# Conditional channel mixing followed by a residual top-two mixture of experts

A Trainium2 kernel in raw Bass, and a series of changes to it. Each change is traced through the code, then its result is given.

The kernel mixes channels with weights chosen per batch, gates every token, and adds the halved ReLU outputs of the chosen experts onto a copy of x in out. Seven early tiles of expert 0 run while routing is still going on; later tiles follow a schedule that DVE computes and publishes through s_sched. Pool gathers rows and scatters results with accumulating indirect DMAs, PE multiplies, ACT and DVE split weights and activations into high and low parts, and SP streams weights into raw. Tile n writes o_first while n is below FIRST, and otherwise o_sb[n % 4]. Semaphores order everything: s_zt counts transposed tiles, s_out finished outputs, s_early and s_add landed scatters, and s_gone the source buffers that are free again.

## The inputs

The reference program's inputs, by name, type and shape:

~~~text
x: float32 [64, 64, 1024]
itok_B_0_15: int32 [64]
L0_cond_weights: float32 [16, 64, 64]
L0_ffn_W_gate: float32 [1024, 8]
L0_ffn_b_gate: float32 [8]
L0_ffn_W_e: float32 [8, 1024, 1024]
L0_ffn_b_e: float32 [8, 1024]
~~~

## The kernel

This version passes the check below. Parts that the changes do not touch are left out, as marked.

~~~python
from contextlib import ExitStack
import numpy as np
import concourse.bass as bass
from concourse import mybir
from concourse.alu_op_type import AluOpType as ALU
P = 128
F32, F32R, BF16 = mybir.dt.float32, mybir.dt.float32r, mybir.dt.bfloat16
I32, U32, F16 = mybir.dt.int32, mybir.dt.uint32, mybir.dt.float16
ACTF = mybir.ActivationFunctionType
AX = mybir.AxisListType
BANK = 512
class Chain:
    def __init__(self, eng, sem):
        self.eng, self.sem, self.n = eng, sem, 0
    def __call__(self, ins):
        self.n += 1
        ins.then_inc(self.sem, 1)
        self.eng.wait_ge(self.sem, self.n)
def build(nc, x, itok, cond_w, gate_w, gate_b, exp_w, exp_b, out, y_dram, table):
    B, C, D = x.shape
    NCOND = cond_w.shape[0]
    E, _, H = exp_w.shape
    TOK = B * C
    PAIR = P // C
    KD = D // P
    NH = H // BANK
    NTILE = TOK // P
    G = 4
    NG = NTILE // G
    EARLY = 7
    FIRST = 3
    TPE = TOK // P
    NT = 2 * TOK // P + E - 1 + EARLY
    NL = NT + 7
    COLS = E * TPE
    Q = 4
    R = P // Q
    DQ = D // Q
    NB = D // R
    WARM = 40
    RAW = 4
    HALF = RAW * H
    SURE = 2 * TOK // P
    OS = 4
    x_rows = x.rearrange("b c t -> (b c) t")
    y_parts = y_dram.rearrange("n (q c) -> (n q) c", q=Q)
    w_rows = exp_w.rearrange("e (k p) h -> (e k p) h", p=P)
    with ExitStack() as ctx:
        def sb(name, shape, dt=F32):
            return ctx.enter_context(nc.sbuf_tensor(name, shape, dt))
        def pb(name, shape, dt=F32):
            return ctx.enter_context(nc.psum_tensor(name, shape, dt))
        def sem(name):
            return ctx.enter_context(nc.semaphore(name))
        with ExitStack() as lent:
            def lend(name, shape, dt=F32):
                return lent.enter_context(nc.sbuf_tensor(name, shape, dt))
            lend("w_hi_0", [P, 2 * HALF])
            turned = lend("turned", [P, 2, NB, P])
        w_hi = sb("w_hi", [P, 4 * HALF], F32R)
        with ExitStack() as lent:
            lend("w_lo_0", [P, 2 * HALF])
            wgb = lend("wgb", [P, NB, R])
            wgc = lend("wgc", [P, NB, E])
            LT = lend("LT", [P, P])
            ident = lend("ident", [P, P])
            o_first = lend("o_first", [P, FIRST, D])
            negs = lend("negs", [1, P])
            from_q = lend("from_q", [P, EARLY, Q], U32)
            spread = lend("spread", [P, P])
            spread_a = lend("spread_a", [P, Q, P])
            counts = lend("counts", [P, COLS], F16)
            place_hot = lend("place_hot", [P, 2, Q, P], F16)
            tile_hot = lend("tile_hot", [P, 2, Q, COLS], F16)
        w_lo = sb("w_lo", [P, 4 * HALF], F32R)
        ys = sb("ys", [P, G, D])
        raw = sb("raw", [P, RAW, H])
        rows = sb("rows", [P, G, D])
        a_hi = sb("a_hi", [P, 2, D], F32R)
        a_lo = sb("a_lo", [P, 2, D], F32R)
        bias = sb("bias", [P, 2 * H])
        idx_all = sb("idx_all", [P, Q, COLS], U32)
        idx_row = sb("idx_row", [P, COLS], U32)
        idx_g = sb("idx_g", [P, 2, Q], U32)
        idx_s = sb("idx_s", [P, OS], U32)
        first = sb("first", [P, EARLY], U32)
        first_f = sb("first_f", [P, EARLY])
        first_to = sb("first_to", [P, EARLY], U32)
        behind = sb("behind", [P, EARLY], U32)
        part_q = sb("part_q", [P, 1])
        tile_e = sb("tile_e", [1, NL], I32)
        tile_s = sb("tile_s", [1, NL], I32)
        tile_c = sb("tile_c", [1, NL], I32)
        tiles_n = sb("tiles_n", [1, 1], I32)
        late_n = sb("late_n", [1, 1], I32)
        stack = sb("stack", [P, Q * E])
        toks_i = sb("toks_i", [P, Q * G], I32)
# ... lines 98 to 115 left out
        def small(n):
            at = taken[0]
            taken[0] += n
            assert taken[0] <= H
            return raw[:, 2, at:at + n]
# ... lines 121 to 140 left out
        used = [0]
        def word(n, parts=P):
            at = used[0]
            used[0] += n
            return words[0:parts, at:at + n]
# ... lines 146 to 191 left out
        STORES = range(NTILE - G, NTILE)
        left = range(0, NTILE - G, 2)
        SPLITS = {5: 0, 7: 1, 10: 2, 13: 3, 16: 4, 19: 5, 23: 6, 26: 7}
        GATE = {G * g + 5: g for g in range(NG - 1)}
        UNSTACK = {G * g + 6: g for g in range(NG - 1)}
        RANKS = {G * g + 8: g for g in range(NG - 2)}
        TABLE = {G * g + 9: g for g in range(NG - 2)}
        PART = {G * t + 10: t for t in range(NG - 2)}
        SHARE = {G * t + 11: t for t in range(NG - 2)}
        HIGH = G * G * P
        def tile(i, c):
            return i * 4 + c, i * 2 + c // 2, c % 4
        def turns(t):
            n, half, m = t
            return half - (2 if m % 2 else 3)
        def out_of(t):
            n, half, m = t
            return o_first[:, n, :] if isinstance(n, int) and n < FIRST else o_sb[m]
        def guard(eng):
            n = eng.value_load(tiles_n[0:1, 0:1], min_val=SURE, max_val=NT)
            def there(t, do):
                with eng.If(n > t):
                    do()
            return there
        def always(t, do):
            do()
        with nc.Block() as block:
            @block.sync
            def _(sp):
                def load(n):
                    sp.dma_start(rows[:, n % G, :], x_rows[n * P:(n + 1) * P, :]).then_inc(s_xin[n % G], 16)
                def store(n):
                    sp.wait_ge(s_xin[n % G], n // G * 16 + 16)
                    sp.dma_start(out[n * P:(n + 1) * P, :], rows[:, n % G, :]).then_inc(s_xout[n % G], 16)
                def load_bias(e):
                    sp.dma_start(bias[:, bass.ds((e % 2) * H, H)],
                                 exp_b[bass.ds(e, 1), :].rearrange("o h -> (o h)").partition_broadcast(P)
                                 ).then_inc(s_bias, 16)
                def load_chunk(e, k):
                    sp.dma_start(raw[:, k % RAW, :], w_rows[bass.ds(e * D + k * P, P), :]).then_inc(s_raw[k % RAW], 16)
                def copy(c):
                    if c >= 2:
                        sp.wait_ge(s_copy[c % 2], c // 2 * 16)
                    at = slice(left[c] * P, (left[c] + 2) * P)
                    sp.dma_start(out[at, :].rearrange("(o r) d -> r o d", o=2),
                                 x_rows[at, :].rearrange("(o r) d -> r o d", o=2)).then_inc(s_copy[c % 2], 16)
                sp.dma_start(cond, itok).then_inc(s_cw, 16)
                for i in range(PAIR):
                    sp.dma_start(cw[C * i:C * (i + 1), :, :], cond_w.rearrange("n c d -> c n d")).then_inc(s_cw, 16)
                for n in range(G):
                    load(n)
                for a in range(Q):
                    sp.dma_start(gb[:, a * E:(a + 1) * E], gate_b.rearrange("(o e) -> o e", o=1)).then_inc(s_gb, 16)
                for n in range(NTILE):
                    if n in STORES:
                        store(n)
                    else:
                        sp.wait_ge(s_y, n + 1)
                        load(n + G)
                copy(0)
                copy(1)
                sp.dma_start(out[TOK:TOK + P, :], x_rows[0:P, :]).then_inc(s_pad, 16)
                sp.wait_ge(s_split, KD)
                load_bias(0)
                for c in range(2, len(left)):
                    copy(c)
                sp.wait_ge(s_alo, EARLY)
                sp.wait_ge(s_bias, 16)
                load_bias(1)
                sp.wait_ge(s_zt, EARLY)
                sp.wait_ge(s_sched, 1)
                sp.wait_ge(s_bd, NTILE * PAIR)
                for k in range(RAW):
                    load_chunk(1, k)
                for t in range(EARLY):
                    sp.wait_ge(s_early[t], 16)
                    sp.sem_inc(s_gone, 1)
                for k in range(RAW, KD):
                    sp.wait_ge(s_split, KD + k - RAW + 1)
                    load_chunk(1, k)
                with sp.Fori(2, E, 1) as e:
                    for k in range(KD):
                        sp.wait_ge(s_split, e * KD + (k - RAW + 1))
                        sp.sem_inc(s_sp, 1)
                        load_chunk(e, k)
                    sp.wait_ge(s_split, e * KD + 1)
                    sp.sem_inc(s_sp, 1)
                    load_bias(e)
                sp.wait_ge(s_bias, 16 * E)
            @block.gpsimd
            def _(pool):
                own = Chain(pool, s_clr)
                own(nc.gpsimd.memset(ident[:, :], 0.0))
                nc.gpsimd.memset(ones, 1.0)
                own(nc.gpsimd.memset(ones_f, 1.0))
                nc.gpsimd.affine_select(out=ident[:, :], in_=ident[:, :], compare_op=ALU.not_equal, fill=1.0,
                                        base=0, pattern=[[-1, P]], channel_multiplier=1)
                own(nc.gpsimd.affine_select(out=before, in_=ones_f, compare_op=ALU.is_gt, fill=0.0,
                                            base=0, pattern=[[1, P]], channel_multiplier=-1))
                nc.gpsimd.iota(rev_i[:, :], pattern=[[-1, E]], base=E, channel_multiplier=0)
                nc.gpsimd.iota(short_i[:, :], pattern=[[0, 1]], base=0, channel_multiplier=1)
# ... lines 293 to 299 left out
                def load_first(k):
                    if k < RAW:
                        pool.wait_ge(s_y, 2 * k + 1)
                    if k == 2:
                        pool.wait_ge(s_const, 3)
                    if k == 3:
                        pool.wait_ge(s_spare, 16)
                    if k >= RAW:
                        pool.wait_ge(s_split, k - RAW + 1)
                    pool.dma_start(chunk[k % RAW], w_rows[k * P:(k + 1) * P, :]).then_inc(s_raw0[k % RAW], 16)
                def split_first(k):
                    pool.wait_ge(s_hi, k + 1)
                    nc.gpsimd.tensor_tensor(w_lo[:, k * H:(k + 1) * H], chunk[k % RAW], w_hi[:, k * H:(k + 1) * H],
                                            ALU.subtract).then_inc(s_split, 1)
                def early(t):
                    if t < 2:
                        pool.wait_ge(s_split, RAW + t + 1)
                    else:
                        pool.wait_ge(s_zt, t - 1)
                    for s in range(G):
                        pool.wait_ge(s_yout[s], 16 * (t + 1))
                    pool.wait_ge(s_from, t + 1)
                    for a in range(Q):
                        pool.indirect_dma_start(
                            out=fetched[t % 2][:, a * DQ:(a + 1) * DQ], out_offset=None,
                            in_=y_parts[0:(1 + (t + 1) * G * P) * Q, :],
                            in_offset=bass.IndirectOffsetOnAxis(ap=from_q[:, t, a:a + 1], axis=0)
                            ).then_inc(s_yx[t % 2], 16)
                def gather(t):
                    n, half, m = t
                    slot = m % 2
                    c = pool.value_load(tile_c[0:1, bass.ds(n, 1)], min_val=0, max_val=COLS - 1)
                    nc.gpsimd.tensor_copy(idx_g[:, slot, :].unsqueeze(2), idx_all[:, :, bass.ds(c, 1)]).then_inc(s_ixg, 1)
                    pool.wait_ge(s_ixg, n - (EARLY - 1))
                    pool.sem_inc(s_step, 1)
                    for a in range(Q):
                        pool.indirect_dma_start(
                            out=rows[:, slot, a * DQ:(a + 1) * DQ], out_offset=None, in_=y_parts[0:(1 + TOK) * Q, :],
                            in_offset=bass.IndirectOffsetOnAxis(ap=idx_g[:, slot, a:a + 1], axis=0)
                            ).then_inc(s_yg[slot], 16)
                def regather(t):
                    pool.wait_ge(s_zt, t[0] - 1)
                    gather(t)
                def scatter_early(t):
                    pool.wait_ge(s_out, t + 1)
                    pool.wait_ge(s_to, 1)
                    pool.indirect_dma_start(
                        out=out, out_offset=bass.IndirectOffsetOnAxis(ap=first_to[:, t:t + 1], axis=0),
                        in_=out_of(tile(0, t)), in_offset=None, compute_op=ALU.add).then_inc(s_early[t], 16)
                def scatter(t):
                    n, half, m = t
                    if isinstance(n, int) and n == EARLY:
                        for i in range(EARLY):
                            pool.wait_ge(s_early[i], 16)
                    else:
                        pool.wait_ge(s_add, (n - EARLY) * 16)
                        pool.sem_inc(s_gone, 1)
                    c = pool.value_load(tile_c[0:1, bass.ds(n, 1)], min_val=0, max_val=COLS - 1)
                    nc.gpsimd.tensor_copy(idx_s[:, m:m + 1], idx_row[:, bass.ds(c, 1)]).then_inc(s_ixs, 1)
                    pool.wait_ge(s_ixs, n - (EARLY - 1))
                    pool.wait_ge(s_out, n + 1)
                    pool.sem_inc(s_step, 1)
                    pool.indirect_dma_start(
                        out=out, out_offset=bass.IndirectOffsetOnAxis(ap=idx_s[:, m:m + 1], axis=0),
                        in_=o_sb[m], in_offset=None, compute_op=ALU.add).then_inc(s_add, 16)
                for k in range(RAW):
                    load_first(k)
                for k in range(RAW):
                    split_first(k)
                    load_first(RAW + k)
                split_first(4)
                early(0)
# ... lines 372 to 374 left out
                split_first(7)
                for t in range(2, EARLY):
                    early(t)
                for s in range(2):
                    pool.wait_ge(s_xout[s], 16 * (len(STORES) // G))
                for s in range(G):
                    pool.wait_ge(s_yout[s], 16 * NG)
                pool.wait_ge(s_idx, 1)
                gather(tile(0, EARLY))
                gather(tile(0, EARLY + 1))
                for j in range(2):
                    pool.wait_ge(s_copy[j], (len(left) + 1 - j) // 2 * 16)
                for s in range(2, G):
                    pool.wait_ge(s_xout[s], 16 * (len(STORES) // G))
                pool.wait_ge(s_pad, 16)
                for t in range(4):
                    scatter_early(t)
                regather(tile(0, 9))
                scatter_early(4)
                regather(tile(0, 10))
                scatter_early(5)
                regather(tile(0, 11))
                scatter_early(6)
                pool.wait_ge(s_idx, 2)
                scatter(tile(0, 7))
                with pool.Fori(2, (SURE - 4) // 4, 1) as i:
                    for c in range(4):
                        regather(tile(i, c + 4))
                        scatter(tile(i, c))
                there = guard(pool)
                with pool.Fori((SURE - 4) // 4, (NT + 3) // 4, 1) as i:
                    for c in range(4):
                        there(i * 4 + c + 4, lambda: regather(tile(i, c + 4)))
                        there(i * 4 + c, lambda: scatter(tile(i, c)))
                pool.wait_ge(s_add, pool.value_load(late_n[0:1, 0:1], min_val=SURE - EARLY, max_val=NT - EARLY) * 16)
            @block.tensor
            def _(pe):
# ... lines 412 to 443 left out
                def share(t):
                    pe.wait_ge(s_part, t + 1)
                    pe.wait_ge(s_LT, min(t + 2, NG))
                    nc.tensor.matmul(psG[:, from_at], spread[:, :], parted, start=True, stop=True
                                     ).then_inc(s_spread, 1)
                def unstack(g):
                    pe.wait_ge(s_LT, g + 1)
                    if g:
                        pe.wait_ge(s_rr, g)
                    nc.tensor.matmul(psR[:, sums_at], LT[:, :], stack[:, :], start=True, stop=False)
                    nc.tensor.matmul(psR[:, sums_at], ones_f[0:1, :], gb, start=False, stop=True).then_inc(s_u, 1)
                def fill(g):
                    if 0 < g <= EARLY:
                        pe.wait_ge(s_part, g)
                    for r in range(2):
                        for a in range(Q):
                            c = r * Q + a
                            pe.wait_ge(s_hot, 2 * (2 * Q * g + c + 1))
                            last = nc.tensor.matmul(psT[:, g // G, :], place_hot[:, r, a, :], tile_hot[:, r, a, :],
                                                    start=(g % G == 0 and c == 0), stop=(g % G == G - 1 and c == 2 * Q - 1),
                                                    skip_group_check=True)
                    last.then_inc(s_tab, 1)
                def fill_all():
                    pe.wait_ge(s_over, 1)
                    pe.wait_ge(s_from, EARLY)
                    for a in range(Q):
                        last = nc.tensor.matmul((psG, psX)[a // 2][:, (a % 2) * COLS:(a % 2 + 1) * COLS],
                                                spread_a[:, a, :], slot_tok, start=True, stop=True,
                                                skip_group_check=True)
                    last.then_inc(s_all, 1)
                def ranks(g):
# ... lines 475 to 485 left out
                    nc.tensor.matmul(psR[:, total_at], ones, seen[:, (g + 1) % 2, :], start=True, stop=True
                                     ).then_inc(s_rank, 1)
                def products(t, ps, e, slot, ks=range(KD), hooks={}):
                    n, half, m = t
                    p = m % 2
                    for k in ks:
                        if k in hooks:
                            hooks[k]()
                        if k == RAW:
                            pe.wait_ge(s_split, (e + 1) * KD)
                        for a, ws in ((a_hi, (w_hi, w_lo)), (a_lo, (w_hi,))):
                            for w in ws:
# ... lines 498 to 503 left out
                    if ks[-1] == KD - 1:
                        last.then_inc(s_mm, 1)
                def early_products(t, ks=range(KD), hooks={}):
                    if ks[0] == 0:
                        pe.wait_ge(s_alo, t + 1)
                        pe.wait_ge(s_split, RAW)
                        if t >= 2:
                            pe.wait_ge(s_bo, t - 1)
                        else:
                            pe.wait_ge(s_yc, NTILE - 1 + t)
                    products(tile(0, t), psO[t % 2], 0, 0, ks, hooks)
                def all_products(t):
                    n, half, m = t
                    e = pe.value_load(tile_e[0:1, bass.ds(n, 1)], min_val=0, max_val=E - 1)
                    slot = pe.snap((e % 2) * (2 * HALF))
                    pe.wait_ge(s_alo, n + 1)
                    pe.wait_ge(s_split, e * KD + RAW)
                    pe.wait_ge(s_bo, n - 1)
                    products(t, psO[m % 2], e, slot)
# ... lines 523 to 562 left out
            def _(act):
                for q in range(Q):
                    act.dma_start(wgc[0:R, q * KD:(q + 1) * KD, :],
                                  gate_w.rearrange("(k q i) e -> q i k e", k=KD, q=Q)[q]).then_inc(s_gw, 16)
                act.wait_ge(s_bd0, 1)
                nc.scalar.activation(warm[:, :], warm[:, :], ACTF.Relu)
                act.wait_ge(s_cw, 16 * (PAIR + 1))
                regs = [act.alloc_register(f"cond{i}") for i in range(G * PAIR)]
                def conditions(g):
                    act.load(regs, cond[0:1, g * (G * PAIR):(g + 1) * (G * PAIR)])
                def diagonal(s):
                    for i in range(PAIR):
                        c = act.snap(regs[s * PAIR + i], min_val=0, max_val=NCOND - 1)
                        at = slice(C * i, C * (i + 1))
                        nc.scalar.copy(wc[at, s, :],
                                       cw[at, bass.ds(c, 1), :].rearrange("p o c -> p (o c)")).then_inc(s_bd, 1)
                def y_out(n):
                    s = n % G
                    act.wait_ge(s_y, n + 1)
                    if n >= G:
                        act.wait_ge(s_yout[s], n // G * 16)
                        act.wait_ge(s_turn, n - G + 1)
                    nc.scalar.copy(ys[:, s, :].rearrange("p (q k j) -> p q k j", q=Q, k=KD),
                                   psO[n % 2][:, :].rearrange("p (k q j) -> p q k j", q=Q, k=KD)).then_inc(s_yc, 1)
                    act.wait_ge(s_yc, n + 1)
                    act.dma_start(y_dram[1 + n * P:1 + (n + 1) * P, :], ys[:, s, :]).then_inc(s_yout[s], 16)
                def logits_out(g):
                    act.wait_ge(s_g, g + 1)
                    if g:
                        act.wait_ge(s_u, g)
                    nc.scalar.copy(LT[:, :], psG[:, 0:P]).then_inc(s_LT, 1)
                def split_first(k):
                    act.wait_ge(s_raw0[k % RAW], (k // RAW + 1) * 16)
                    nc.scalar.copy(w_hi[:, k * H:(k + 1) * H], chunk[k % RAW]).then_inc(s_hi, 1)
                def split_hi(h):
                    for k in range(RAW):
                        at = ((h + 2) % 4) * HALF + k * H
                        act.wait_ge(s_raw[k], h * 16 + 16)
                        nc.scalar.copy(w_hi[:, bass.ds(at, H)], raw[:, k, :]).then_inc(s_hi, 1)
                def relu(t):
                    n, half, m = t
                    act.wait_ge(s_bo, n + 1)
                    nc.scalar.activation(out_of(t), out_of(t), ACTF.Relu, scale=0.5).then_inc(s_out, 1)
                def early_hi(t):
                    act.wait_ge(s_zt, t + 1)
                    if t >= 2:
                        act.wait_ge(s_mm, t - 1)
                    nc.scalar.copy(a_hi[:, t % 2, :], early_t).then_inc(s_ahi, 1)
                def parts(t):
                    n, half, m = t
                    act.wait_ge(s_zt, n + 1)
                    act.wait_ge(s_mm, n - 1)
                    nc.scalar.copy(a_hi[:, m % 2, :], ys[:, m % 2, :]).then_inc(s_ahi, 1)
# ... lines 616 to 649 left out
                def split_to(target):
                    with act.While(lambda: act.snap(reg) < target):
                        split_hi(act.snap(reg))
                        act.reg_add(reg, reg, 1)
                def needed(n):
                    e = act.value_load(tile_e[0:1, bass.ds(n, 1)], min_val=0, max_val=E - 1)
                    split_to(act.snap(e * 2))
                def ahead(n):
                    to = act.value_load(tile_s[0:1, bass.ds(n, 1)], min_val=0, max_val=2 * E)
                    with act.If(act.snap(reg) < to):
                        split_hi(act.snap(reg))
                        act.reg_add(reg, reg, 1)
                def step(i, c, run):
                    v = i * 4 + c
                    run(v, lambda: parts(tile(i, c)))
                    run(v - 1, lambda: (needed(v - 1), relu(tile(i, c - 1))))
                    run(v, lambda: ahead(v))
                act.wait_ge(s_sched, 1)
                parts(tile(0, EARLY))
                relu(tile(0, EARLY - 1))
                ahead(EARLY)
                with act.Fori(2, SURE // 4, 1) as i:
                    for c in range(4):
                        step(i, c, always)
                there = guard(act)
                with act.Fori(SURE // 4, (NT + 4) // 4, 1) as i:
                    for c in range(4):
                        step(i, c, there)
                split_to(2 * (E - 1))
            @block.vector
            def _(dve):
                own = Chain(dve, s_dve)
                V = nc.vector
                V.memset(warm[:, :], 0.0).then_inc(s_bd0, 1)
                V.memset(wgb[:, :, :], 0.0)
                V.memset(negs[:, :], -1.0)
                own(V.memset(seen[:, :, :], 0.0))
                dve.wait_ge(s_const, 1)
                V.tensor_copy(it_f, it_i)
                own(V.tensor_scalar(short_i[:, :], short_i[:, :], 5, None, ALU.logical_shift_right))
                own(V.tensor_copy(part_q[:, :], short_i[:, :]))
                own(V.tensor_copy(rev[:, :], rev_i[:, :]))
                own(V.tensor_scalar(less, rev[0:1, :].unsqueeze(1).to_broadcast([1, Q, E]), float(TPE * P),
                                    -float(E * TPE * P), ALU.mult, ALU.add))
                own(V.tensor_tensor(stack[:, :], ident[:, 0:R], ident[:, R:2 * R], ALU.add))
                for j in range(2, Q):
                    own(V.tensor_tensor(stack[:, :], stack[:, :], ident[:, j * R:(j + 1) * R], ALU.add))
                own(V.tensor_copy(spread[:, :].rearrange("p (a i) -> p a i", a=Q), stack[:, :].unsqueeze(1).to_broadcast([P, Q, R])))
                own(V.tensor_reduce(quarter, ident[:, :].rearrange("p (a i) -> p a i", a=Q), AX.X, ALU.add))
# ... lines 699 to 707 left out
                GE = [P, Q, E]
                revb = rev[:, :].unsqueeze(1).to_broadcast(GE)
                def turn_tokens(n):
                    s, g = n % G, n // G
                    dve.wait_ge(s_yc, n + 1)
                    if g >= 2:
                        dve.wait_ge(s_g, g - 1)
                    V.transpose(turned[:, g % 2, :, s * R:(s + 1) * R],
                                ys[:, s, :].rearrange("p (b i) -> p b i", i=R)).then_inc(s_turn, 1)
                def gate_blocks():
                    dve.wait_ge(s_gw, Q * 16)
                    dve.wait_ge(s_gr, (Q - 1) * 16)
                    for a in range(Q):
                        at = slice(a * R, (a + 1) * R)
                        own(V.tensor_copy(wgb[at, :, a * E:(a + 1) * E], wgc[at, :, :]))
                    dve.sem_inc(s_wg, 1)
                def split_lo(h):
                    for k in range(RAW):
                        at = ((h + 2) % 4) * HALF + k * H
                        dve.wait_ge(s_hi, (h + 2) * RAW + (k + 1))
                        V.tensor_tensor(w_lo[:, bass.ds(at, H)], raw[:, k, :], w_hi[:, bass.ds(at, H)],
                                        ALU.subtract).then_inc(s_split, 1)
                def choose(g):
                    dve.wait_ge(s_u, g + 1)
# ... lines 732 to 745 left out
                def slots(g):
# ... lines 747 to 762 left out
                    for r in range(2):
                        for a in range(Q):
                            n = g % G * Q + a
                            V.tensor_scalar(place_hot[:, r, a, :], counts[:, 0:P], in_tile[:, r, a:a + 1],
                                            toks[:, n:n + 1], ALU.is_equal, ALU.mult).then_inc(s_hot, 1)
                            V.tensor_scalar(tile_hot[:, r, a, :], counts[:, :], of_tile[:, r, a:a + 1], None,
                                            ALU.is_equal).then_inc(s_hot, 1)
                def schedule():
                    own(V.tensor_scalar(cnt_f[:, :], psR[0:1, total_at], P - 1, None, ALU.add))
                    own(V.tensor_tensor(cnt_f[:, 0:1], cnt_f[:, 0:1], less[:, 0, 0:1], ALU.subtract))
                    own(V.tensor_copy(cnt_i[:, :], cnt_f[:, :]))
                    own(V.tensor_scalar(ntile_i[:, :], cnt_i[:, :], 7, None, ALU.logical_shift_right))
                    V.tensor_copy(ntile[:, :], ntile_i[:, :])
                    own(V.memset(prefix[:, :, :], 0.0))
                    own(V.tensor_copy(prefix[:, 0, E:2 * E], ntile[:, :]))
                    dist, side = 1, 0
                    while dist < E:
                        own(V.tensor_tensor(prefix[:, 1 - side, E:2 * E], prefix[:, side, E:2 * E],
                                            prefix[:, side, E - dist:2 * E - dist], ALU.add))
                        dist, side = dist * 2, 1 - side
                    base = prefix[:, side, E - 1:2 * E]
                    V.tensor_copy(tiles_n[:, :], base[:, E:E + 1])
                    V.tensor_scalar(late_n[:, :], base[:, E:E + 1], -float(EARLY), None, ALU.add)
                    own(V.tensor_scalar(jump[:, :], ntile[:, :], -1.0, TPE, ALU.mult, ALU.add))
                    SH = [1, NL, E - 1]
                    own(V.tensor_tensor(ge, it_f.unsqueeze(2).to_broadcast(SH),
                                        base[:, 1:E].unsqueeze(1).to_broadcast(SH), ALU.is_ge))
                    own(V.tensor_reduce(sums[:, 0, :], ge, AX.X, ALU.add))
                    own(V.tensor_tensor(ge, ge, jump[:, 0:E - 1].unsqueeze(1).to_broadcast(SH), ALU.mult))
                    own(V.tensor_reduce(sums[:, 1, :], ge, AX.X, ALU.add))
                    V.tensor_copy(tile_e[:, :], sums[:, 0, :])
                    V.tensor_tensor(tile_c[:, :], sums[:, 1, :], it_f, ALU.add)
                    own(V.tensor_scalar(halves, sums[:, 0, :], 1.0, E - 1, ALU.add, ALU.min))
                    own(V.tensor_scalar(tile_s[:, :], halves, 2.0, None, ALU.mult))
                    dve.sem_inc(s_sched, 1)
                def part(t):
                    dve.wait_ge(s_tab, t + 1)
                    if t < G:
                        own(V.tensor_copy(first_f[:, t:t + 1], psT[:, 0, t:t + 1]))
                    else:
                        own(V.tensor_copy(both.unsqueeze(2), psT[:, :, t:t + 1]))
                        own(V.tensor_scalar(first_f[:, t:t + 1], both[:, 1:2], 0.0, float(HIGH), ALU.is_gt, ALU.mult))
                        own(V.scalar_tensor_tensor(first_f[:, t:t + 1], both[:, 1:2], first_f[:, t:t + 1], both[:, 0:1],
                                                   ALU.add, ALU.add))
# ... lines 807 to 810 left out
                def read_from(t):
                    dve.wait_ge(s_spread, t + 1)
                    own(V.tensor_scalar(from_q[:, t, :], psG[:, from_at], float(Q), part_q[:, :], ALU.mult, ALU.add))
                    dve.sem_inc(s_from, 1)
                def read_all():
                    dve.wait_ge(s_tab, NG)
                    dve.wait_ge(s_yout[0], 16 * NG)
                    own(V.tensor_scalar(slot_high, psT[:, 1, :], 0.0, float(HIGH), ALU.is_gt, ALU.mult))
                    own(V.tensor_tensor(slot_high, slot_high, psT[:, 1, :], ALU.add))
                    own(V.tensor_tensor(slot_tok, slot_high, psT[:, 0, :], ALU.add))
                    dve.sem_inc(s_over, 1)
                def to_out(to, tok, src, empty):
                    own(V.tensor_scalar(src, tok, float(P - 1), None, ALU.add))
                    own(V.tensor_scalar(empty, src, 1, P // 2, ALU.logical_shift_right, ALU.bitwise_and))
                    own(V.scalar_tensor_tensor(src, empty, P // 2, src, ALU.bitwise_xor, ALU.bitwise_xor))
                    own(V.tensor_scalar(empty, src, float(P), empty_to[:, :], ALU.is_lt, ALU.mult))
                    own(V.scalar_tensor_tensor(to, src, -float(P), empty, ALU.add, ALU.add))
                def finish(t, e):
                    n, half, m = t
                    dve.wait_ge(s_bias, e * 16 + 16)
                    dve.wait_ge(s_mm, n + 1)
                    V.tensor_tensor(out_of(t), psO[m % 2][:, :], bias[:, bass.ds((e % 2) * H, H)], ALU.add).then_inc(s_bo, 1)
                def finish_early(t):
                    if t >= FIRST and t % OS < 2:
                        dve.wait_ge(s_xout[t % OS + 2], 16 * (len(STORES) // G))
                    elif t >= FIRST:
                        dve.wait_ge(s_yout[t % OS], 16 * NG)
                    finish(tile(0, t), 0)
                def turn_early(t):
                    dve.wait_ge(s_yx[t % 2], (t // 2 + 1) * (Q * 16))
                    if t:
                        dve.wait_ge(s_alo, t)
                    else:
                        dve.wait_ge(s_split, KD)
                    V.transpose(early_t.rearrange("p (k a i) -> p k a i", k=KD, a=Q),
                                fetched[t % 2].rearrange("p (a k j) -> p k a j", k=KD, a=Q)).then_inc(s_zt, 1)
                def early_lo(t):
                    dve.wait_ge(s_ahi, t + 1)
                    V.tensor_tensor(a_lo[:, t % 2, :], early_t, a_hi[:, t % 2, :], ALU.subtract).then_inc(s_alo, 1)
                def turn_rows(t):
                    n, half, m = t
                    p = m % 2
                    dve.wait_ge(s_yg[p], turns(t) * (Q * 16))
                    V.transpose(ys[:, p, :].rearrange("p (k a i) -> p k a i", k=KD, a=Q),
                                rows[:, p, :].rearrange("p (a k j) -> p k a j", k=KD, a=Q)).then_inc(s_zt, 1)
                def returned(t):
                    dve.wait_ge(s_alo, t[0] - 1)
                    turn_rows(t)
                def parts(t):
                    n, half, m = t
                    p = m % 2
                    dve.wait_ge(s_ahi, n + 1)
                    V.tensor_tensor(a_lo[:, p, :], ys[:, p, :], a_hi[:, p, :], ALU.subtract).then_inc(s_alo, 1)
                def first_out(lo, hi):
                    to_out(first_to[:, lo:hi], first_f[:, lo:hi], first[:, lo:hi], behind[:, lo:hi])
                    dve.sem_inc(s_to, 1)
# ... lines 867 to 916 left out
                def split_to(target):
                    with dve.While(lambda: dve.snap(reg) < target):
                        split_lo(dve.snap(reg))
                        dve.reg_add(reg, reg, 1)
                def needed(n):
                    e = dve.value_load(tile_e[0:1, bass.ds(n, 1)], min_val=0, max_val=E - 1)
                    split_to(dve.snap(e * 2))
                    return e
                def ahead(n):
                    to = dve.value_load(tile_s[0:1, bass.ds(n, 1)], min_val=0, max_val=2 * E)
                    with dve.If(dve.snap(reg) < to):
                        split_lo(dve.snap(reg))
                        dve.reg_add(reg, reg, 1)
                def finish_last(t):
                    e = needed(t[0])
                    dve.wait_ge(s_gone, t[0] - (OS - 1))
                    finish(t, e)
                def step(i, c, run):
                    v = i * 4 + c
                    run(v, lambda: parts(tile(i, c)))
                    run(v + 1, lambda: returned(tile(i, c + 1)))
                    run(v - 1, lambda: finish_last(tile(i, c - 1)))
                    run(v, lambda: ahead(v))
                turn_rows(tile(0, EARLY))
                parts(tile(0, EARLY))
                turn_rows(tile(0, EARLY + 1))
                finish_early(EARLY - 1)
                dve.wait_ge(s_gone, FIRST)
                ahead(EARLY)
                with dve.Fori(2, SURE // 4 - 1, 1) as i:
                    for c in range(4):
                        step(i, c, always)
                there = guard(dve)
                with dve.Fori(SURE // 4 - 1, (NT + 4) // 4, 1) as i:
                    for c in range(4):
                        step(i, c, there)
                split_to(2 * (E - 1))
_INS = ["x", "itok_B_0_15", "L0_cond_weights", "L0_ffn_W_gate", "L0_ffn_b_gate", "L0_ffn_W_e", "L0_ffn_b_e"]
def kernel(**inputs):
    import numpy as _np
    import concourse.bacc as _bacc
    from concourse import mybir as _mybir
    from concourse.bass_utils import run_bass_kernel_spmd as _run
    nc = _bacc.Bacc("TRN2", target_bir_lowering=False, num_devices=1)
    arrays, aps = {}, []
    for name in _INS:
        a = _np.ascontiguousarray(inputs[name])
        if name == "itok_B_0_15":
            a = a.reshape(1, -1)
        arrays[f"in_{name}"] = a
        aps.append(nc.dram_tensor(f"in_{name}", a.shape, _mybir.dt.from_np(a.dtype), kind="ExternalInput").ap())
    batches, channels, features = arrays["in_x"].shape
    experts = arrays["in_L0_ffn_W_e"].shape[0]
    tokens = batches * channels
    out = nc.dram_tensor("out", (tokens + P, features), F32, kind="ExternalOutput").ap()
    y_dram = nc.dram_tensor("y_rows", (tokens + P, features), F32).ap()
    table = nc.dram_tensor("slot_table", (experts * tokens, 1), U32).ap()
    build(nc, *aps, out, y_dram, table)
    r = _run(nc, [arrays], core_ids=[0])
    return r.results[0]["out"][:tokens].reshape(batches, channels, features)
~~~

## The check

Each version is built for the chip and then run in the instruction-level simulator with its race detector on. The run must end, and the outputs must be finite and agree with the reference within bounds. A version can fail by a data race (a PSUM bank conflict among them), a semaphore race, a deadlock, NaN or inf, wrong values, a read of memory that it has not written, or a refusal by the build. The simulator fills memory that was never written with NaN and refuses most reads of bytes that still belong to an earlier tile.

## Change 1, to the kernel above

This one passes the check and is taken as given; a later change starts from it.

~~~diff
--- before.py
+++ after.py
@@ -28,7 +28,7 @@
     G = 4
     NG = NTILE // G
     EARLY = 7
-    FIRST = 3
+    FIRST = 4
     TPE = TOK // P
     NT = 2 * TOK // P + E - 1 + EARLY
     NL = NT + 7
@@ -64,15 +64,16 @@
             wgc = lend("wgc", [P, NB, E])
             LT = lend("LT", [P, P])
             ident = lend("ident", [P, P])
-            o_first = lend("o_first", [P, FIRST, D])
             negs = lend("negs", [1, P])
-            from_q = lend("from_q", [P, EARLY, Q], U32)
             spread = lend("spread", [P, P])
             spread_a = lend("spread_a", [P, Q, P])
             counts = lend("counts", [P, COLS], F16)
             place_hot = lend("place_hot", [P, 2, Q, P], F16)
             tile_hot = lend("tile_hot", [P, 2, Q, COLS], F16)
+            lend("w_lo_2", [P, HALF - (NB * R + NB * E + 3 * P + P + Q * P + COLS // 2 + Q * P + Q * COLS)])
+            o_first = lend("o_first", [P, FIRST, D])
         w_lo = sb("w_lo", [P, 4 * HALF], F32R)
+        from_q = sb("from_q", [P, EARLY, Q], U32)
         ys = sb("ys", [P, G, D])
         raw = sb("raw", [P, RAW, H])
         rows = sb("rows", [P, G, D])
@@ -261,13 +262,9 @@
                 sp.wait_ge(s_zt, EARLY)
                 sp.wait_ge(s_sched, 1)
                 sp.wait_ge(s_bd, NTILE * PAIR)
-                for k in range(RAW):
-                    load_chunk(1, k)
-                for t in range(EARLY):
-                    sp.wait_ge(s_early[t], 16)
-                    sp.sem_inc(s_gone, 1)
-                for k in range(RAW, KD):
-                    sp.wait_ge(s_split, KD + k - RAW + 1)
+                for k in range(KD):
+                    if k >= RAW:
+                        sp.wait_ge(s_split, KD + k - RAW + 1)
                     load_chunk(1, k)
                 with sp.Fori(2, E, 1) as e:
                     for k in range(KD):
@@ -341,6 +338,9 @@
                     pool.wait_ge(s_zt, t[0] - 1)
                     gather(t)
                 def scatter_early(t):
+                    if t:
+                        pool.wait_ge(s_early[t - 1], 16)
+                        pool.sem_inc(s_gone, 1)
                     pool.wait_ge(s_out, t + 1)
                     pool.wait_ge(s_to, 1)
                     pool.indirect_dma_start(
@@ -349,11 +349,10 @@
                 def scatter(t):
                     n, half, m = t
                     if isinstance(n, int) and n == EARLY:
-                        for i in range(EARLY):
-                            pool.wait_ge(s_early[i], 16)
+                        pool.wait_ge(s_early[EARLY - 1], 16)
                     else:
                         pool.wait_ge(s_add, (n - EARLY) * 16)
-                        pool.sem_inc(s_gone, 1)
+                    pool.sem_inc(s_gone, 1)
                     c = pool.value_load(tile_c[0:1, bass.ds(n, 1)], min_val=0, max_val=COLS - 1)
                     nc.gpsimd.tensor_copy(idx_s[:, m:m + 1], idx_row[:, bass.ds(c, 1)]).then_inc(s_ixs, 1)
                     pool.wait_ge(s_ixs, n - (EARLY - 1))
@@ -666,15 +665,16 @@
                     run(v, lambda: ahead(v))
                 act.wait_ge(s_sched, 1)
                 parts(tile(0, EARLY))
+                ahead(EARLY)
                 relu(tile(0, EARLY - 1))
-                ahead(EARLY)
-                with act.Fori(2, SURE // 4, 1) as i:
+                step(2, 0, always)
+                with act.Fori(2, SURE // 4 - 1, 1) as i:
                     for c in range(4):
-                        step(i, c, always)
+                        step(i, c + 1, always)
                 there = guard(act)
-                with act.Fori(SURE // 4, (NT + 4) // 4, 1) as i:
+                with act.Fori(SURE // 4 - 1, (NT + 4) // 4, 1) as i:
                     for c in range(4):
-                        step(i, c, there)
+                        step(i, c + 1, there)
                 split_to(2 * (E - 1))
             @block.vector
             def _(dve):
@@ -939,17 +939,22 @@
                     run(v, lambda: ahead(v))
                 turn_rows(tile(0, EARLY))
                 parts(tile(0, EARLY))
+                ahead(EARLY)
                 turn_rows(tile(0, EARLY + 1))
                 finish_early(EARLY - 1)
+                parts(tile(0, EARLY + 1))
+                returned(tile(0, EARLY + 2))
                 dve.wait_ge(s_gone, FIRST)
-                ahead(EARLY)
+                dve.wait_ge(s_yout[3], 16 * NG)
+                finish_last(tile(0, EARLY))
+                ahead(EARLY + 1)
                 with dve.Fori(2, SURE // 4 - 1, 1) as i:
                     for c in range(4):
-                        step(i, c, always)
+                        step(i, c + 1, always)
                 there = guard(dve)
                 with dve.Fori(SURE // 4 - 1, (NT + 4) // 4, 1) as i:
                     for c in range(4):
-                        step(i, c, there)
+                        step(i, c + 1, there)
                 split_to(2 * (E - 1))
 _INS = ["x", "itok_B_0_15", "L0_cond_weights", "L0_ffn_W_gate", "L0_ffn_b_gate", "L0_ffn_W_e", "L0_ffn_b_e"]
 def kernel(**inputs):
~~~

## Change 2, on top of change 1

This one passes the check and is taken as given; some later changes start from it.

~~~diff
--- before.py
+++ after.py
@@ -349,10 +349,11 @@
                 def scatter(t):
                     n, half, m = t
                     if isinstance(n, int) and n == EARLY:
-                        pool.wait_ge(s_early[EARLY - 1], 16)
+                        for i in range(EARLY):
+                            pool.wait_ge(s_early[i], 16)
                     else:
                         pool.wait_ge(s_add, (n - EARLY) * 16)
-                    pool.sem_inc(s_gone, 1)
+                        pool.sem_inc(s_gone, 1)
                     c = pool.value_load(tile_c[0:1, bass.ds(n, 1)], min_val=0, max_val=COLS - 1)
                     nc.gpsimd.tensor_copy(idx_s[:, m:m + 1], idx_row[:, bass.ds(c, 1)]).then_inc(s_ixs, 1)
                     pool.wait_ge(s_ixs, n - (EARLY - 1))
@@ -386,13 +387,15 @@
                 for s in range(2, G):
                     pool.wait_ge(s_xout[s], 16 * (len(STORES) // G))
                 pool.wait_ge(s_pad, 16)
-                for t in range(4):
-                    scatter_early(t)
+                scatter_early(0)
                 regather(tile(0, 9))
+                scatter_early(1)
+                regather(tile(0, 10))
+                scatter_early(2)
+                scatter_early(3)
+                regather(tile(0, 11))
                 scatter_early(4)
-                regather(tile(0, 10))
                 scatter_early(5)
-                regather(tile(0, 11))
                 scatter_early(6)
                 pool.wait_ge(s_idx, 2)
                 scatter(tile(0, 7))
@@ -944,7 +947,6 @@
                 finish_early(EARLY - 1)
                 parts(tile(0, EARLY + 1))
                 returned(tile(0, EARLY + 2))
-                dve.wait_ge(s_gone, FIRST)
                 dve.wait_ge(s_yout[3], 16 * NG)
                 finish_last(tile(0, EARLY))
                 ahead(EARLY + 1)
~~~

## Change 3, on top of change 2

~~~diff
--- before.py
+++ after.py
@@ -349,11 +349,10 @@
                 def scatter(t):
                     n, half, m = t
                     if isinstance(n, int) and n == EARLY:
-                        for i in range(EARLY):
-                            pool.wait_ge(s_early[i], 16)
+                        pool.wait_ge(s_early[EARLY - 1], 16)
                     else:
                         pool.wait_ge(s_add, (n - EARLY) * 16)
-                        pool.sem_inc(s_gone, 1)
+                    pool.sem_inc(s_gone, 1)
                     c = pool.value_load(tile_c[0:1, bass.ds(n, 1)], min_val=0, max_val=COLS - 1)
                     nc.gpsimd.tensor_copy(idx_s[:, m:m + 1], idx_row[:, bass.ds(c, 1)]).then_inc(s_ixs, 1)
                     pool.wait_ge(s_ixs, n - (EARLY - 1))
~~~

The change makes the first late scatter wait on s_early[EARLY - 1] alone and increment s_gone as the later scatters do. Two things are to be checked: whether that one wait implies that all earlier early scatters have landed, and whether s_gone never exceeds the number of scatters whose source buffers are free for finish_last.

In the version it starts from, `scatter_early(t)` for t = 1 to 6 begins with `pool.wait_ge(s_early[t - 1], 16)`. Pool therefore cannot issue early scatter 6 until scatters 0 to 5 have each reached their full 16. The remaining `pool.wait_ge(s_early[EARLY - 1], 16)` covers scatter 6 itself, so the one wait stands for all seven before `scatter(tile(0, 7))` adds into `out`.

Only Pool increments s_gone. The six increments in `scatter_early` leave it at 6 with scatters 0 to 5 landed; the new one in the first late scatter makes it 7, after `s_early[6]`. For n of 8 or more, `scatter` waits for s_add at (n-7)*16, which is scatters 7 to n-1, and then makes s_gone n. A count of n thus always means scatters 0 to n-1 have landed. `finish_last(n)` waits for n-3, so for n of 8 or more scatter n-4, the last reader of `o_sb[n % 4]`, is done; with FIRST at 4, tile 7 is the first to write `o_sb[3]`. From 7 on each count now comes one step sooner than before, and the counts up to 6 come where they did, so no DVE wait needs a later Pool step than it already did.

Verdict: it passes the check.

Result: the version passed the check.

## Change 4, to the kernel above

~~~diff
--- before.py
+++ after.py
@@ -929,7 +929,7 @@
                         dve.reg_add(reg, reg, 1)
                 def finish_last(t):
                     e = needed(t[0])
-                    dve.wait_ge(s_gone, t[0] - (OS - 1))
+                    dve.wait_ge(s_add, (t[0] - (OS - 1)) * 16)
                     finish(t, e)
                 def step(i, c, run):
                     v = i * 4 + c
@@ -941,7 +941,7 @@
                 parts(tile(0, EARLY))
                 turn_rows(tile(0, EARLY + 1))
                 finish_early(EARLY - 1)
-                dve.wait_ge(s_gone, FIRST)
+                dve.wait_ge(s_add, FIRST * 16)
                 ahead(EARLY)
                 with dve.Fori(2, SURE // 4 - 1, 1) as i:
                     for c in range(4):
~~~

The change replaces DVE's two waits on s_gone, in finish_last and before ahead(EARLY), by waits on s_add scaled by 16. Two things are to be checked: whether s_add can reach FIRST * 16 through scatters that need nothing from DVE beyond that wait, and whether the s_add count in finish_last corresponds to the scatter that last read the same o_sb buffer.

s_add is incremented only in `scatter`, 16 per late tile starting with tile 7. `FIRST * 16` is 48, the landing of scatters 7, 8 and 9. Before DVE's wait, s_zt is 9: seven early tiles, `turn_rows(tile(0, EARLY))` and `turn_rows(tile(0, EARLY + 1))`. Pool's order up to its first late scatter includes `regather(tile(0, 9))`, `regather(tile(0, 10))` and `regather(tile(0, 11))`, which wait for s_zt 8, 9 and 10.

The first two pass. The tenth transpose is `returned` of tile 9, inside DVE's first `step`, after the wait. So Pool stands at `regather(tile(0, 11))` with s_zt at 9, `scatter(tile(0, 7))` is never issued, s_add stays 0, and DVE never leaves its wait for 48. The circle is closed.

The count in `finish_last` is wrong as well. Tile 7 would await s_add 64, which is scatters 7 to 10, although scatter 7 itself needs tile 7 finished; the early scatters that free its buffer are not in s_add at all. DVE never gets there, because the wait before `ahead(EARLY)` comes first.

Verdict: it deadlocks.

Result: the version deadlocked.

~~~text
DeadlockException: Deadlock detected!
simulate(): machine quiescent with 6 timeline(s) still parked — deadlock:
  Core 0: PL waits for DVE, DVE waits for PL.
  The program has branches, so an instruction said to be still to come may never run.
  Core 0: PL is stuck at I-639 (TensorLoad, kernel.py:331): s_zt (Sem166) is 9 and must be >= 10. DVE I-7562 (StreamTranspose, kernel.py:854) would add 1, but comes 24 instructions after I-7472, where DVE is stuck; 7 more instructions would add to it.
  Core 0: DVE is stuck at I-7472 (TensorLoad, kernel.py:926): s_add (Sem172) is 0 and must be >= 48. PL I-698 (DMACopy, kernel.py:362) would add 16, but comes 28 instructions after I-639, where PL is stuck; 8 more instructions would add to it.
[cut]
~~~

## Change 5, on top of change 2

~~~diff
--- before.py
+++ after.py
@@ -266,6 +266,9 @@
                     if k >= RAW:
                         sp.wait_ge(s_split, KD + k - RAW + 1)
                     load_chunk(1, k)
+                for t in range(EARLY):
+                    sp.wait_ge(s_early[t], 16)
+                    sp.sem_inc(s_gone, 1)
                 with sp.Fori(2, E, 1) as e:
                     for k in range(KD):
                         sp.wait_ge(s_split, e * KD + (k - RAW + 1))
@@ -349,8 +352,7 @@
                 def scatter(t):
                     n, half, m = t
                     if isinstance(n, int) and n == EARLY:
-                        for i in range(EARLY):
-                            pool.wait_ge(s_early[i], 16)
+                        pool.wait_ge(s_early[EARLY - 1], 16)
                     else:
                         pool.wait_ge(s_add, (n - EARLY) * 16)
                         pool.sem_inc(s_gone, 1)
~~~

The change adds a loop on SP that increments s_gone after each s_early, and reduces the first late scatter's waits to s_early[EARLY - 1]. Two things are to be checked: whether s_gone, with the increments in scatter_early and on SP, counts each finished scatter no more than once, and whether s_early[EARLY - 1] implies that all early scatters have landed.

In the version it starts from, `scatter_early(t)` for t = 1 to 6 runs `pool.sem_inc(s_gone, 1)` after `s_early[t - 1]` reaches 16. The new SP loop adds one more after each of `s_early[0]` to `s_early[6]`. That makes 13 increments for seven scatters, from two engines, and no Pool increment waits for one of SP's. SP can run its loop early: its chunk loads need s_split 9 to 12, which DVE's `ahead(EARLY)` supplies.

`finish_last(tile(0, EARLY))` waits for s_gone at 7 - 3 = 4, meant as scatters 0 to 3. With only scatters 0 and 1 landed, SP can have added two and Pool two. Which increments satisfy the wait depends on timing, so Pool's and SP's updates race for it. DVE may then go on to `split_lo(1)`, which overwrites `o_first` slots 2 and 3 before they are scattered; that damage lies behind the wait, so the race on s_gone is met first.

The second place holds: `pool.wait_ge(s_early[t - 1], 16)` chains the early scatters, and `s_early[EARLY - 1]` covers all seven.

Verdict: it fails with a semaphore race.

Result: the version failed with a semaphore race.

~~~text
SemaphoreRace: Pool (I-627) increments semaphore 161:s_gone from 5 to 6 and is not ordered after DVE (I-9955)'s wait for it >= 4, which can be met by SP (I-175) (incremented it to 2), SP (I-177) (incremented it to 3) and also by SP (I-175) (incremented it to 2) and this update: on hardware the wait may pass after either.
~~~

## Change 6, on top of change 2

~~~diff
--- before.py
+++ after.py
@@ -349,11 +349,10 @@
                 def scatter(t):
                     n, half, m = t
                     if isinstance(n, int) and n == EARLY:
-                        for i in range(EARLY):
-                            pool.wait_ge(s_early[i], 16)
+                        pool.wait_ge(s_early[EARLY - 1], 16)
                     else:
                         pool.wait_ge(s_add, (n - EARLY) * 16)
-                        pool.sem_inc(s_gone, 1)
+                    pool.sem_inc(s_gone, 1)
                     c = pool.value_load(tile_c[0:1, bass.ds(n, 1)], min_val=0, max_val=COLS - 1)
                     nc.gpsimd.tensor_copy(idx_s[:, m:m + 1], idx_row[:, bass.ds(c, 1)]).then_inc(s_ixs, 1)
                     pool.wait_ge(s_ixs, n - (EARLY - 1))
@@ -947,6 +946,7 @@
                 finish_early(EARLY - 1)
                 parts(tile(0, EARLY + 1))
                 returned(tile(0, EARLY + 2))
+                dve.wait_ge(s_gone, FIRST)
                 dve.wait_ge(s_yout[3], 16 * NG)
                 finish_last(tile(0, EARLY))
                 ahead(EARLY + 1)
~~~

The change makes the first late scatter wait on s_early[EARLY - 1] alone and increment s_gone, and adds a DVE wait for s_gone to reach FIRST before finish_last(tile(0, EARLY)). Two things are to be checked: whether Pool can raise s_gone to FIRST without DVE passing that wait, and whether s_gone equals the number of scatters known to be finished.

DVE's added wait needs s_gone at FIRST = 4, which Pool reaches at the head of `scatter_early(4)`. In Pool's order `regather` of tiles 9, 10 and 11 comes before it, waiting for s_zt 8, 9 and 10. DVE supplies them ahead of its wait: `turn_rows(tile(0, EARLY))`, `turn_rows(tile(0, EARLY + 1))` and `returned(tile(0, EARLY + 2))`. The last reads rows gathered by `regather(tile(0, 9))`, which needs s_zt 8. Scatters 0 to 3 need s_out up to 4, from early tiles, so no Pool step up to count 4 depends on the wait.

Pool alone increments s_gone. In `scatter_early(t)`, t = 1 to 6, the increment follows `pool.wait_ge(s_early[t - 1], 16)`, so count t means scatters 0 to t-1 have landed. The first late scatter waits for `s_early[EARLY - 1]` and makes it 7; the chain already covered scatters 0 to 5. `scatter(n)` from 8 on waits for s_add (n-7)*16 and makes it n. `finish_last(n)` at n-3 therefore finds scatter n-4 landed, and count 4 frees every `o_first` slot before half 1 is split.

Verdict: it passes the check.

Result: the version passed the check.

## Change 7, to the kernel above

~~~diff
--- before.py
+++ after.py
@@ -341,6 +341,8 @@
                     pool.wait_ge(s_zt, t[0] - 1)
                     gather(t)
                 def scatter_early(t):
+                    if t:
+                        pool.wait_ge(s_early[t - 1], 16)
                     pool.wait_ge(s_out, t + 1)
                     pool.wait_ge(s_to, 1)
                     pool.indirect_dma_start(
@@ -349,8 +351,7 @@
                 def scatter(t):
                     n, half, m = t
                     if isinstance(n, int) and n == EARLY:
-                        for i in range(EARLY):
-                            pool.wait_ge(s_early[i], 16)
+                        pool.wait_ge(s_early[EARLY - 1], 16)
                     else:
                         pool.wait_ge(s_add, (n - EARLY) * 16)
                         pool.sem_inc(s_gone, 1)
@@ -387,13 +388,15 @@
                 for s in range(2, G):
                     pool.wait_ge(s_xout[s], 16 * (len(STORES) // G))
                 pool.wait_ge(s_pad, 16)
-                for t in range(4):
-                    scatter_early(t)
+                scatter_early(0)
                 regather(tile(0, 9))
+                scatter_early(1)
+                scatter_early(2)
+                scatter_early(3)
+                regather(tile(0, 10))
                 scatter_early(4)
-                regather(tile(0, 10))
+                regather(tile(0, 11))
                 scatter_early(5)
-                regather(tile(0, 11))
                 scatter_early(6)
                 pool.wait_ge(s_idx, 2)
                 scatter(tile(0, 7))
~~~

The change makes each scatter_early wait for the one before, leaves the first late scatter one s_early wait, and interleaves the early scatters differently with the regather calls. Two things are to be checked: whether each regather's s_zt wait can be met given the s_gone counts DVE needs first, and whether s_early[EARLY - 1] implies that every early scatter has landed.

DVE waits for `s_gone` at FIRST = 3 with s_zt at 9, after transposing tiles 7 and 8. SP supplies 3 once `s_early[0]` to `s_early[2]` reach 16; the one `regather` that Pool has ahead of those scatters is `regather(tile(0, 9))`, needing s_zt 8. `regather(tile(0, 10))` needs 9, also present. `regather(tile(0, 11))` needs 10, which `returned` of tile 9 gives in DVE's first `step`, reachable once s_gone is 3. That step's `finish_last` needs 4, from scatter 3, issued before `regather(tile(0, 10))`. SP loads chunks 4 to 7 only after `s_early[6]`; DVE's next `ahead` needs them, but by then s_zt is 10 and Pool can issue scatters 5 and 6.

`scatter_early(t)` for t = 1 to 6 now starts with `pool.wait_ge(s_early[t - 1], 16)`, so scatter 6 is issued after 0 to 5 have landed, and `s_early[EARLY - 1]` at 16 covers all seven. Pool's first s_gone increment, in `scatter` of tile 8, follows `regather` of tile 12, whose s_zt 11 lies behind that `ahead`. SP's seven increments therefore precede it.

Verdict: it passes the check.

Result: the version passed the check.

## Change 8, to the kernel above

~~~diff
--- before.py
+++ after.py
@@ -349,11 +349,10 @@
                 def scatter(t):
                     n, half, m = t
                     if isinstance(n, int) and n == EARLY:
-                        for i in range(EARLY):
-                            pool.wait_ge(s_early[i], 16)
+                        pool.wait_ge(s_early[EARLY - 1], 16)
                     else:
                         pool.wait_ge(s_add, (n - EARLY) * 16)
-                        pool.sem_inc(s_gone, 1)
+                    pool.sem_inc(s_gone, 1)
                     c = pool.value_load(tile_c[0:1, bass.ds(n, 1)], min_val=0, max_val=COLS - 1)
                     nc.gpsimd.tensor_copy(idx_s[:, m:m + 1], idx_row[:, bass.ds(c, 1)]).then_inc(s_ixs, 1)
                     pool.wait_ge(s_ixs, n - (EARLY - 1))
~~~

The change makes the first late scatter wait on s_early[EARLY - 1] alone and has every late scatter increment s_gone. Two things are to be checked: whether s_gone, which SP also increments, never runs ahead of the scatters that have released their o_sb buffers, and whether every early scatter has landed in out before the first late scatter starts.

SP adds one to s_gone after each of `s_early[0]` to `s_early[6]`, and the diff lets Pool add one at the head of `scatter(tile(0, 7))`, before that scatter's s_out wait. Pool gets there past `regather(tile(0, 11))`, which needs s_zt 10 from DVE's `returned` of tile 9. DVE can then stand at `finish_last` of tile 7, awaiting 4, and nothing that Pool waits for up to its increment comes after that wait. If SP has counted three, Pool's increment can be the fourth, so SP's and Pool's updates race for the wait.

Count 4 is meant as scatter 3 landed. FIRST is 3, so tile 3 was written to `o_sb[3]`, which tile 7 overwrites as soon as DVE passes.

The second place holds. `scatter_early` has no wait on its predecessor, but the Trainium skill's DMA: Bandwidth & Descriptors page says that on SWDGE all 16 engines post the +1, and that each one lands only after every earlier write from that engine. `s_early[EARLY - 1]` at 16 therefore covers scatters 0 to 5 as well, so tile 7 does not accumulate into `out` beside them.

Verdict: it fails with a semaphore race.

Result: the version failed with a semaphore race.

~~~text
SemaphoreRace: Pool (I-673) increments semaphore 161:s_gone from 7 to 8 and is not ordered after DVE (I-9647)'s wait for it >= 4, which can be met by SP (I-173) (incremented it to 4) and also by this update: on hardware the wait may pass after either.
~~~

## Change 9, on top of change 2

~~~diff
--- before.py
+++ after.py
@@ -28,7 +28,7 @@
     G = 4
     NG = NTILE // G
     EARLY = 7
-    FIRST = 4
+    FIRST = 3
     TPE = TOK // P
     NT = 2 * TOK // P + E - 1 + EARLY
     NL = NT + 7
@@ -349,11 +349,10 @@
                 def scatter(t):
                     n, half, m = t
                     if isinstance(n, int) and n == EARLY:
-                        for i in range(EARLY):
-                            pool.wait_ge(s_early[i], 16)
+                        pool.wait_ge(s_early[EARLY - 1], 16)
                     else:
                         pool.wait_ge(s_add, (n - EARLY) * 16)
-                        pool.sem_inc(s_gone, 1)
+                    pool.sem_inc(s_gone, 1)
                     c = pool.value_load(tile_c[0:1, bass.ds(n, 1)], min_val=0, max_val=COLS - 1)
                     nc.gpsimd.tensor_copy(idx_s[:, m:m + 1], idx_row[:, bass.ds(c, 1)]).then_inc(s_ixs, 1)
                     pool.wait_ge(s_ixs, n - (EARLY - 1))
@@ -947,6 +946,7 @@
                 finish_early(EARLY - 1)
                 parts(tile(0, EARLY + 1))
                 returned(tile(0, EARLY + 2))
+                dve.wait_ge(s_gone, FIRST)
                 dve.wait_ge(s_yout[3], 16 * NG)
                 finish_last(tile(0, EARLY))
                 ahead(EARLY + 1)
~~~

The change sets FIRST to 3, makes the first late scatter wait on s_early[EARLY - 1] and increment s_gone, and adds a DVE wait for s_gone to reach FIRST. Two things are to be checked: whether tile 3's scatter has finished reading o_sb[3] before finish_last reuses it, and whether o_first is fully scattered before split_lo writes its part of w_lo.

With FIRST = 3, `finish_early(3)` takes the branch `elif t >= FIRST` and waits for `s_yout[3]` at 16*NG before it writes `o_sb[3]`. Tile 7 also has m = 3. Its `finish_last` waits for s_gone at 7 - 3 = 4, which Pool sets at the head of `scatter_early(4)`, after `pool.wait_ge(s_early[t - 1], 16)` saw scatter 3 complete. Pool gets there past `regather` of tiles 9, 10 and 11, needing s_zt 8, 9 and 10; DVE has transposed tiles 7, 8 and 9 before its s_gone waits.

The filler does not depend on FIRST, so the three slots start at word 3*HALF of `w_lo`, where only `split_lo(1)` can first write. `ahead(EARLY)` performs half 0 at 2*HALF. Any call for half 1 follows `dve.wait_ge(s_gone, FIRST)`, and count 3 comes in `scatter_early(3)` after `s_early[0]` to `s_early[2]`. All three slots have been read. `scatter(tile(0, 7))` makes the count 7 after `s_early[6]`, which the chain orders behind every other early scatter, and `scatter(n)` makes it n.

Verdict: it passes the check.

Result: the version passed the check.
